# A change to a kernel

A Trainium2 kernel in raw Bass for eight cores. Each change is traced through the code before it is run; then its result is given, and at the end why.

## The inputs

From the reference program:

~~~python
kernel_name = 'mk_decoder_postln_d2_seqx_r4_b2a90a'
~~~

The reference program's inputs, by name, type and shape, before any split over the cores:

~~~text
x: float32 [4, 512, 256]
ctx_1024: float32 [4, 64, 256]
mask_Bx1xSxS2_bf0: bool [4, 1, 512, 64]
L0_attn_W_qkv: float32 [256, 768]
L0_attn_b_qkv: float32 [768]
L0_attn_W_out: float32 [256, 256]
L0_attn_b_out: float32 [256]
L0_xattn_Wq: float32 [256, 256]
L0_xattn_bq: float32 [256]
L0_xattn_Wk: float32 [256, 256]
L0_xattn_bk: float32 [256]
L0_xattn_Wv: float32 [256, 256]
L0_xattn_bv: float32 [256]
L0_xattn_Wo: float32 [256, 256]
L0_xattn_bo: float32 [256]
L0_ffn_routing_W: float32 [8, 256]
L0_ffn_expert_bias: float32 [8]
L0_ffn_sW1: float32 [256, 128]
L0_ffn_sb1: float32 [128]
L0_ffn_sW2: float32 [128, 256]
L0_ffn_sb2: float32 [256]
L0_ffn_rW1: float32 [8, 256, 128]
L0_ffn_rb1: float32 [8, 128]
L0_ffn_rW2: float32 [8, 128, 256]
L0_ffn_rb2: float32 [8, 256]
L1_attn_W: float32 [768, 256]
L1_attn_b: float32 [768]
L1_xattn_q_w: float32 [256, 256]
L1_xattn_q_b: float32 [256]
L1_xattn_k_w: float32 [256, 256]
L1_xattn_k_b: float32 [256]
L1_xattn_v_w: float32 [256, 256]
L1_xattn_v_b: float32 [256]
L1_xattn_o_w: float32 [256, 256]
L1_xattn_o_b: float32 [256]
L1_ffn_w_router: float32 [256, 8]
L1_ffn_w1: float32 [8, 256, 512]
L1_ffn_w3: float32 [8, 256, 512]
L1_ffn_w2: float32 [8, 512, 256]
L1_ffn_sw1: float32 [256, 512]
L1_ffn_sw3: float32 [256, 512]
L1_ffn_sw2: float32 [512, 256]
~~~

## The kernel

This version passes the check below. Parts that the changes do not touch are left out, as marked.

~~~python
from contextlib import ExitStack
import concourse.bass as bass
from concourse import mybir
F32 = mybir.dt.float32
F32R = mybir.dt.float32r
BF16 = mybir.dt.bfloat16
U8 = mybir.dt.uint8
U32 = mybir.dt.uint32
ALU = mybir.AluOpType
ACT = mybir.ActivationFunctionType
AX = mybir.AxisListType
P = 128
CORES = 8
B, S, D = 4, 512, 256
NT, KC = S // P, D // P
H, DH = 16, 16
SK = 64
# ... lines 18 to 21 left out
HT = S // H
NJ = HT * H // P
TR = HT // NJ
HALF = S // 2
HN = HALF // P
QW = 64
HPT = P // HT
GROUPS = NT * NJ
RING = 3
LEAD = NJ + 1
# ... lines 32 to 38 stand in the diff
CH = HB1 * (NE + 1)
NR, N13, N2, NM = 6, 4, 3, 3
GATES_AT = 6
AHEAD, BEHIND = 3, 3
W_COLS = {"a_q": 512, "a_kv": 1024,
# ... lines 44 to 58 left out
    return out, at
WO, W_ALL = offsets(W_COLS)
RO, R_ALL = offsets(ROW_COLS)
CO, C_ALL = offsets(COL_COLS)
KO, K_ALL = offsets(CONST_COLS)
# ... lines 64 to 77 stand in the diff
    for program in halves:
        next(program)
    for h in ORDER[engine]:
        next(halves[int(h)], None)
HALF_EVENTS = {
# ... lines 83 to 94 left out
    "pool_made": {"x_bias0": 1, "ln0_ep": 1, "ln0_rs": 1, "x_bias1": 1, "ln1_ep": 1, "ln1_rs": 1, "x_bias2": 1,
                  "g_p": 1, "ln2_ep": 1, "ln2_rs": 1},
}
HALF_DMAS = "x_in xt_in".split()
SEMS = """w_c w_c2 w_bc w_aq w_akv w_rows w_rows2 w_o w_b w_d ctx_in pen_in f0_in pen cast setup a_pad a_one a_bias dve_own0 dve_own1 dve_owna
# ... lines 100 to 109 stand in the diff
            return ctx.enter_context(nc.sbuf_tensor(name, shape, dt))
        W = sb("W", [P, W_ALL])
        BR = sb("BR", [P, R_ALL])
        BC = sb("BC", [P, C_ALL])
        K = sb("K", [P, K_ALL])
# ... lines 115 to 120 stand in the diff
        vb = [sb(f"vb{i}", [P, H // 2, 2, DH + 1]) for i in range(2)]
        mask8 = sb("mask8", [P, NT, SK], U8)
        pen = sb("pen", [P, NT, SK])
        raw13 = fbuf[:].rearrange("p a b -> p (a b)")[:, 0:NR * 512].rearrange("p (n b) -> p n b", b=512)
        raw2 = fbuf[:].rearrange("p a b -> p (a b)")[:, NR * 512:NR * 768].rearrange("p (n b) -> p n b", b=D)
        w13h, w13l = sb("w13h", [P, N13, 512], F32R), sb("w13l", [P, N13, 512], F32R)
        w2h, w2l = sb("w2h", [P, N2, D], F32R), sb("w2l", [P, N2, D], F32R)
        hmh, hml = sb("hmh", [P, NM, HALF], F32R), sb("hml", [P, NM, HALF], F32R)
        XTh, XTl = sb("XTh", [P, KC, HALF], F32R), sb("XTl", [P, KC, HALF], F32R)
        def both(name, shape, dt=F32):
            return [sb(f"{name}{h}", shape, dt) for h in range(2)]
        X, XT = both("X", [P, HN, D]), both("XT", [P, KC, HALF])
# ... lines 133 to 153 left out
        ex = [r[:].rearrange("p (j s) -> p j s", j=HN) for r in r_d]
# ... lines 155 to 166 left out
        nmax, rsum, rinv = both("nmax", [P, 2 * H]), both("rsum", [P, 2 * H]), both("rinv", [P, 2 * H])
# ... lines 168 to 171 left out
        qw = sb("qw", [P, KC, 2 * QW])
        qwa = sb("qwa", [P, 2, KC, QW])
        wmax = sb("wmax", [P, 8])
        otw = otok[0][:, 0, :]
        psum = ctx.enter_context(nc.psum_tensor("psum", [P, 8, 512], F32))
        bank = [psum[:, i, :] for i in range(8)]
# ... lines 178 to 200 left out
        def row(name):
            a, b = RO[name]
            return BR[:, a:b]
# ... lines 204 to 206 left out
        def const(name):
            a, b = KO[name]
            return K[:, a:b]
        ident = const("ident")
        class Own:
            def __init__(self, engine, sem):
                self.engine, self.sem, self.n = engine, sem, 0
            def mark(self, instruction):
                self.n += 1
                instruction.then_inc(self.sem, 1)
            def wait(self):
                self.engine.wait_ge(self.sem, self.n)
        with nc.Block() as block:
            @block.sync
            def _(sp):
                def load_first(c):
                    if c >= NR:
                        sp.wait_ge(s["f_13l"], c - NR + 1)
                    sp.dma_start(raw13[:, c % NR], experts[c, :, 0:512]).then_inc(f_w13[c % NR], 16)
                def load_second(c):
                    if c >= NR:
                        sp.wait_ge(s["f_2l"], c - NR + 1)
# ... lines 229 to 262 left out
                sp.wait_ge(s["f_ln"], HN)
                sp.dma_start(out.rearrange("(t p) d -> p t d", p=P), X[0][:]).then_inc(s["f_out"], 16)
                sp.wait_ge(s["f_out"], 16)
            @block.tensor
            def _(pe):
                mm, tr = nc.tensor.matmul, nc.tensor.transpose
                def feature_major(dst, wt, m0, rhs):
                    for k in range(KC):
                        last = mm(dst, wt[:, k, m0:m0 + P], rhs[:, k, :], start=(k == 0), stop=(k == KC - 1))
                    return last
                def token_major(dst, src, t, wt):
                    for k in range(KC):
                        last = mm(dst, src[:, k, t * P:(t + 1) * P], wt[:, k, :], start=(k == 0), stop=(k == KC - 1))
                    return last
# ... lines 277 to 283 stand in the diff
                    if n in (1, 2):
# ... lines 285 to 290 stand in the diff
                                    cols_ = (2 * i + blk + KC) * SK
                                    for k in range(KC):
                                        last = mm(bank[3][:, cols_:cols_ + SK], w(name)[:, k, blk * P:(blk + 1) * P],
                                                  cT[:, k, 0, :], start=(k == 0), stop=(k == KC - 1))
                        if n == 2:
# ... lines 296 to 302 stand in the diff
                                          start=(k == 0), stop=(k == KC - 1))
                        last.then_inc(s["c_v"], 1)
                def heads(i):
                    return slice(HT * i, HT * i + HT)
                def project_queries(t):
                    h, u = divmod(t, HN)
# ... lines 309 to 314 left out
                    else:
                        pe.wait_ge(s["a_qr"], 3)
# ... lines 317 to 334 left out
                def score(group_, i):
# ... lines 336 to 342 left out
                    elif n < 2:
                        pe.wait_ge(s["a_qr"], n + 1)
                    mm(bank[n % RING][:, 0:P * (g + 1)], Q2[t][heads(i), g * P:(g + 1) * P],
                       K2[t][heads(i), 0:P * (g + 1)], start=True, stop=True)
                def hide_later(group_, i):
                    g = group_ % NJ
                    n = HPT * group_ + SCORE_ORDER.index(i)
                    if n == 0:
                        pe.wait_ge(s["cast"], 2)
                    mm(bank[n % RING][:, P * g:P * (g + 1)], identb[:], causalb[:], start=False, stop=True,
                       skip_group_check=True).then_inc(s["a_s"], 1)
                def fill(n):
                    if n < HPT * GROUPS:
                        pe.wait_ge(s["a_mx"], n - RING + 1)
                        for _ in range(FILLERS):
                            mm(bank[n % RING][:, :], identb[:], causalb[:].unsqueeze(1).to_broadcast([P, 4, P]),
                               start=True, stop=True)
                def scores(group_):
                    for j in (0, 2):
# ... lines 362 to 364 left out
                            hide_later(group_, i)
                        if group_ == NJ:
                            fill(HPT * group_ + j + 2)
                def turn_maxima(t):
# ... lines 369 to 376 stand in the diff
                def shifted(t, kb_, i, fill_first=False):
                    m = HPT * (NJ * t + kb_) + i
                    if kb_ == 0 and i == 0:
                        pe.wait_ge(s["a_qm"], t + 1)
                    if m >= RING:
                        pe.wait_ge(s["a_ex"], m - RING + 1)
                    elif m == 0:
                        pe.wait_ge(s["a_v"], NT)
# ... lines 385 to 398 left out
                def turn_sums(t):
                    pe.wait_ge(s["a_sa"], t + 1)
                    if t == NT - 1:
                        pe.wait_ge(s["a_ex"], HPT * GROUPS)
                        to = bank[5]
                    else:
                        pe.wait_ge(s["a_qm"], t + 2)
                        if t == 0:
                            pe.wait_ge(s["c_vb"], 4)
# ... lines 408 to 427 left out
                def half(h):
# ... lines 429 to 439 left out
                    for t in range(HN):
# ... lines 441 to 444 left out
                        if t == 0 and h == 0:
                            pe.wait_ge(s["a_mx"], HPT * GROUPS)
# ... lines 447 to 451 left out
                    else:
                        pe.wait_ge(s["a_ot"], NT)
# ... lines 454 to 457 left out
                    for blk in range(KC):
                        if blk:
                            yield
                        feature_major(m_[blk][:, 0:HALF], w("x0_q"), blk * P, XT[h]).then_inc(g["x_q"], 1)
# ... lines 462 to 464 left out
                    for u in range(2 * HN):
                        t, k = divmod(u, 2)
                        for i in range(4):
                            last = mm(m_[i][:, u * P:(u + 1) * P], qT[h][32 * i:32 * i + 32, k, t * P:(t + 1) * P],
                                      kb[0][32 * i:32 * i + 32, k, 2 * i:2 * i + 2, :], start=(u == 0), stop=True,
                                      skip_group_check=True)
# ... lines 471 to 568 left out
                scores(1)
                project_keys(2)
                values(1)
                scores(2)
                project_queries(3)
# ... lines 574 to 583 stand in the diff
                    ahead = n + LEAD
                    for j in (0, 2):
                        for i in (j, j + 1):
                            shifted(t, kb_, i)
                            if ahead < GROUPS:
                                score(ahead, SCORE_ORDER[i])
                        if ahead < GROUPS:
                            for i in (j, j + 1):
                                hide_later(ahead, SCORE_ORDER[i])
                        if j == 0:
                            if n:
                                weighted(n - 1)
                            if kb_ == NJ - 1:
# ... lines 597 to 606 stand in the diff
                        mm(spare[:, :], identb[:], causalb[:].unsqueeze(1).to_broadcast([P, 4, P]), start=True, stop=True)
                for j in range(NT):
                    h, t = divmod(j, HN)
                    if j == 0:
                        for o in range(2):
# ... lines 612 to 620 left out
                for j in range(NT):
                    h, tk = divmod(j, HN)
                    pe.wait_ge(s["d_ex"], j + 1)
                    pe.wait_ge(s["d_vn"], j + 1)
                    for t in range(HN):
                        last = mm(bank[4][:, t * D:(t + 1) * D], ex[h][:, tk, t * P:(t + 1) * P], v_d[h][:, tk, :],
# ... lines 627 to 633 stand in the diff
                pe.wait_ge(s["xt4_a"], 1)
                for n, name in enumerate(("x1_q", "x1_qs")):
                    for blk in range(KC):
                        for k in range(KC):
                            last = mm(bank[6][:, (2 * n + blk) * QW:(2 * n + blk + 1) * QW],
# ... lines 639 to 648 stand in the diff
                for pr in range(4):
                    last = tr(bank[5][:, pr * P:(pr + 1) * P], pb[0][:, 0, pr * P:(pr + 1) * P], ident)
                last.then_inc(s["w_tp"], 1)
                pe.wait_ge(s["w_pt"], 1)
# ... lines 653 to 657 left out
                last.then_inc(s["w_pv"], 1)
                keep_warm(4)
                pe.wait_ge(s["w_on"], 1)
                for k in range(KC):
                    last = tr(bank[7][:, k * P:k * P + QW], otw[0:QW, k * P:(k + 1) * P], ident[0:QW, 0:QW])
                last.then_inc(s["w_op"], 1)
                pe.wait_ge(s["w_oa"], 1)
                for k in range(KC):
                    last = mm(bank[5][0:QW, 0:D], OT[0][:, k, 0:QW], w("x1_o")[:, k, :], start=(k == 0), stop=(k == KC - 1))
                last.then_inc(s["w_out"], 1)
                keep_warm(14)
                FH, FY = bank[2:6], bank[6:8]
                for t in range(HN):
                    pe.wait_ge(s["ln4_done"], t + 1)
# ... lines 672 to 677 stand in the diff
                    mm(dst, ll, rh, start=False, stop=False, skip_group_check=True)
                    return mm(dst, lh, rl, start=False, stop=stop, skip_group_check=True)
# ... lines 680 to 691 stand in the diff
                                             (w13h[:, k % N13, w_at], w13l[:, k % N13, w_at]),
                                             (XTh[:, kc, :], XTl[:, kc, :]), kc == 0, kc == KC - 1)
                        last.then_inc(s["f_h"], 1)
                    if k == 0:
# ... lines 696 to 702 left out
                    if k >= BEHIND:
                        c = k - BEHIND
                        e, hb = divmod(c, HB1)
                        pe.wait_ge(s["f_hl"], c + 1)
                        pe.wait_ge(s["f_2l"], c + 1)
                        if hb == 0 and e == 1:
                            pe.wait_ge(s["q_ls"], 1)
                        if hb == 0 and e >= 2:
                            pe.wait_ge(s["f_ev"], e - 1)
# ... lines 712 to 715 left out
                        last.then_inc(s["f_y"], 1)
            @block.scalar
            def _(act):
                A = nc.scalar.activation
                def key_side(t):
                    act.wait_ge(s["a_kt"], t + 1)
                    A(K2[t], KT[t], ACT.Identity, bias=const("kones"), scale=const("krows")).then_inc(s["a_k2"], 1)
                def value_side(t):
                    act.wait_ge(s["a_vt"], t + 1)
                    act.wait_ge(s["a_one"], NT)
# ... lines 726 to 736 left out
                def turned_sums(t):
                    act.wait_ge(s["a_sp"], t + 1)
                    src = bank[5 if t == NT - 1 else 3][:, P:(KC + 1) * P].rearrange("p (k s) -> p k s", k=KC)
                    A(XT[t // HN][:, :, (t % HN) * P:(t % HN + 1) * P], src, ACT.Copy).then_inc(s["a_sat"], 1)
                def half(h):
                    m_, g = M[h], group[h]
                    def turned(dst, ps, done):
                        act.wait_ge(*at(h, ps))
                        A(dst[:, 0, :], m_[2][:, 0:HALF], ACT.Copy).then_inc(g[done], 1)
                    if h == 1:
                        for m in range(HPT * (GROUPS - NJ), HPT * GROUPS):
                            yield
                            exponent(m)
                            if m == HPT * (GROUPS - 1) - 1:
                                yield
                                turned_sums(NT - 2)
                        yield
                        turned_sums(NT - 1)
                    yield
# ... lines 756 to 762 stand in the diff
                    for u in range(2 * HN + 1):
                        if u < 2 * HN:
                            yield
                            act.wait_ge(*at(h, "x_sub", u + 1))
                            if u >= 2:
                                act.wait_ge(*at(h, "x_tp", u - 1))
                            A(pb[h][:, u % 2, :], sc[h][:, u, :, :].rearrange("p a b -> p (a b)"), ACT.Exp)\
                                .then_inc(g["x_ex"], 1)
                        if u >= 1:
# ... lines 772 to 776 left out
                            A(ptb[h][:, b_ % 2, :], m_[b_ % 2][:, :], ACT.Copy).then_inc(g["x_pt"], 1)
# ... lines 778 to 781 left out
                    for e in range(NE + 1):
# ... lines 783 to 789 left out
                        if e == 0:
                            yield
                            act.wait_ge(*at(h, "g_a"))
                            A(ga[h][:, 1], ga[h][:, 0], ACT.Exp).then_inc(g["g_e"], 1)
                            yield
                            act.wait_ge(*at(h, "g_b1"))
                            A(ga[h][:, 4], ga[h][:, 2], ACT.Ln).then_inc(g["g_l"], 1)
                    yield
                    turned(XT[h], "xt3_ps", "xt3_a")
                    for blk in range(KC):
                        yield
                        act.wait_ge(*at(h, "d_qk", KC))
                        A(qT[h][:, blk, :], m_[0][:, blk * HALF:(blk + 1) * HALF], ACT.Identity,
                          bias=col("d_q")[:, blk:blk + 1], scale=1.0 / D).then_inc(g["d_q"], 1)
# ... lines 804 to 812 left out
                value_side(NT - 1)
                for n in range(GROUPS - NJ):
                    for i in range(HPT):
                        exponent(HPT * n + i)
# ... lines 817 to 827 stand in the diff
                        act.wait_ge(s["f_h"], c - N13 + 1)
                    A(w13h[:, c % N13], raw13[:, c % NR], ACT.Copy).then_inc(s["f_13h"], 1)
                def split_second(c):
                    act.wait_ge(f_w2[c % NR], 16 * (c // NR + 1))
                    if c >= N2:
                        act.wait_ge(s["f_y"], c - N2 + 1)
# ... lines 834 to 839 stand in the diff
                act.wait_ge(s["w_sub"], 1)
                A(pb[0][:, 0, :], sc[0][:, 0, :, :].rearrange("p a b -> p (a b)"), ACT.Exp).then_inc(s["w_ex"], 1)
                act.wait_ge(s["w_tp"], 1)
                A(ptb[0][:, 0, :], bank[5][:, :], ACT.Copy).then_inc(s["w_pt"], 1)
                act.wait_ge(s["w_op"], 1)
                A(OT[0][:, :, 0:QW], bank[7][:, 0:KC * P].rearrange("p (k q) -> p k q", k=KC)[:, :, 0:QW], ACT.Copy)\
                    .then_inc(s["w_oa"], 1)
                act.wait_ge(s["q_tp"], 1)
                A(XTh[:, 0, :], bank[0][:, 0:HALF], ACT.Copy).then_inc(s["q_xh"], 1)
                A(XT[0][:, 0, :], bank[0][:, 0:HALF], ACT.Copy).then_inc(s["q_ta"], 1)
                for k in range(CH + 1):
                    if k < CH:
                        act.wait_ge(s["f_h"], k + 1)
                        if k >= 2:
                            act.wait_ge(s["f_m"], k - 1)
                        A(hsF[:, k % 2, :], bank[2 + k % 4][:, 0:HALF], ACT.Tanh, scale=0.5).then_inc(s["f_s"], 1)
                    if k >= 1:
                        c = k - 1
                        act.wait_ge(s["f_m"], c + 1)
                        if c >= NM:
                            act.wait_ge(s["f_y"], c - NM + 1)
                        A(hmh[:, c % NM, :], hmF[:, c % NM, :], ACT.Copy).then_inc(s["f_hh"], 1)
                    if k == GATES_AT:
                        act.wait_ge(s["q_a"], 1)
                        A(ga[0][:, 1, :, 0:1], ga[0][:, 0, :, 0:1], ACT.Exp).then_inc(s["q_e"], 1)
# ... lines 865 to 869 left out
            def _(pool):
                expo = const("expo")
                nought = pool.to_reg(0.0)
                def query_side(t):
                    pool.wait_ge(s["a_qr"], t + 1)
                    pool.tensor_tensor(Q2[t], QR[t % 2], qside[:], ALU.add).then_inc(s["a_q2"], 1)
                def keys_and_values(t):
                    pool.wait_ge(s["a_kr"], t + 1)
                    pool.tensor_tensor(KT[t].rearrange("p (r c) -> p r c", c=H), KR[t % 2].rearrange("p (r c) -> p r c", c=H),
                                       col("a_kv").unsqueeze(1).to_broadcast([P, HT, H]), ALU.add).then_inc(s["a_kt"], 1)
                def keep(n):
                    for i in range(0, HPT, 2):
                        pool.wait_ge(s["a_ex"], HPT * n + i + 2)
# ... lines 883 to 885 left out
                def half(h):
                    g = group[h]
                    def rsqrt(st):
                        pool.wait_ge(*at(h, f"ln{st}_ag"))
                        pool.tensor_scalar(veps[h][:], mv[h][:, :, 1], EPS, None, ALU.add).then_inc(g[f"ln{st}_ep"], 1)
                        pool.wait_ge(*at(h, f"ln{st}_ep"))
                        pool.tensor_tensor(rstd[h][:], veps[h][:], expo[:, 0:HN], ALU.pow).then_inc(g[f"ln{st}_rs"], 1)
# ... lines 893 to 920 left out
                def rsqrt(st):
                    pool.wait_ge(s[f"ln{st}_ag"], HN)
                    pool.tensor_scalar(veps[0][:], mv[0][:, :, 1], EPS, None, ALU.add).then_inc(s[f"ln{st}_ep"], 1)
                    pool.wait_ge(s[f"ln{st}_ep"], 1)
                    pool.tensor_tensor(rstd[0][:], veps[0][:], expo[:, 0:HN], ALU.pow).then_inc(s[f"ln{st}_rs"], 1)
# ... lines 926 to 937 left out
                for n in range(GROUPS - NJ):
                    keep(n)
                    if n == 3:
                        pool.wait_ge(s["w_c2"], 16)
                        pool.wait_ge(s["c_kc"], 4)
                        pool.tensor_tensor(kr[:, 2], kr[:, 0], kr[:, 1], ALU.add).then_inc(s["c_kc"], 1)
                    if n in (NJ, NJ + 1):
                        blk = n - NJ
                        pool.wait_ge(s["c_kc"], 5)
                        pool.tensor_tensor(kb[1][:, blk], kr[:, 2, blk].unsqueeze(1).to_broadcast([P, 8, SK]),
# ... lines 948 to 967 stand in the diff
                        rest_of_first(c)
                    if c > AHEAD:
                        rest_of_second(c - AHEAD - 1)
                rsqrt(5)
            @block.vector
            def _(v):
# ... lines 974 to 1002 left out
                def context(n):
                    blkmask = const("blk").unsqueeze(2).to_broadcast([P, 8, SK])
                    def keys(i, blk):
                        return bank[3][:, (2 * i + blk + KC) * SK:(2 * i + blk + KC + 1) * SK]
                    if n == 0:
                        v.wait_ge(s["c_tp"], 1)
                        V.tensor_copy(cT[:], bank[3][:, 6 * SK:8 * SK].rearrange("p (k n) -> p k n", k=KC)
                                      .unsqueeze(2).to_broadcast([P, KC, 2, SK])).then_inc(s["c_ct"], 1)
                    if n == 2:
                        v.wait_ge(s["w_c2"], 16)
                        v.wait_ge(s["c_k"], 1)
                        rk = const("ropek")
                        for blk in range(KC):
                            V.scalar_tensor_tensor(kr[:, 0, blk], keys(1, blk), col("x1_k")[:, blk:blk + 1], rk[:, 0:SK],
                                                   ALU.add, ALU.mult).then_inc(s["c_kc"], 1)
                            V.scalar_tensor_tensor(kr[:, 1, blk], keys(2, blk), col("x1_ks")[:, blk:blk + 1],
                                                   rk[:, SK:2 * SK], ALU.add, ALU.mult).then_inc(s["c_kc"], 1)
                    if n == 3:
                        for blk in range(KC):
                            V.scalar_tensor_tensor(kb[0][:, blk], keys(0, blk).unsqueeze(1).to_broadcast([P, 8, SK]),
                                                   col("x0_k")[:, blk:blk + 1], blkmask, ALU.add, ALU.mult)\
                                .then_inc(s["c_kb0"], 1)
                    if n == NJ:
                        v.wait_ge(s["c_v"], 1)
                        v.wait_ge(s["w_rows"], 16)
                        v.wait_ge(s["setup"], 2)
                        for i in range(2):
                            for part in range(2):
                                rows_ = slice(SK * part, SK * part + SK)
                                src = bank[3][rows_, i * D:(i + 1) * D].rearrange("p (a b e) -> p a b e", b=2, e=DH)
                                bias = row(f"x{i}_v")[rows_].rearrange("p (a b e) -> p a b e", b=2, e=DH)
                                V.tensor_tensor(vb[i][rows_, :, part, 0:DH], src[:, :, part, :], bias[:, :, part, :], ALU.add)\
                                    .then_inc(s["c_vb"], 1)
                def prepare():
                    v.wait_ge(s["w_bc"], 16)
                    V.tensor_scalar_mul(col("x0_q"), col("x0_q"), SCALE_X).then_inc(s["cast"], 1)
                    V.tensor_scalar_mul(col("d_q"), col("d_q"), 1.0 / D).then_inc(s["cast"], 1)
                    V.tensor_scalar_mul(col("f0_b1h"), col("f0_b1"), 0.5).then_inc(s["cast"], 1)
# ... lines 1041 to 1045 left out
                def turn_queries(t):
# ... lines 1047 to 1051 left out
                    V.transpose(QR[t % 2].rearrange("p (r c) -> p c r", c=H), bank[Q_BANK[t]][:, :]).then_inc(s["a_qr"], 1)
# ... lines 1053 to 1066 left out
                def put_maxima(t):
                    v.wait_ge(s["a_nt"], t + 1)
                    rows_ = Q2[t].rearrange("p (g s) -> p g s", g=NJ)
                    V.tensor_tensor(rows_, rows_, bank[3][:, 0:P].unsqueeze(1).to_broadcast([P, NJ, P]), ALU.mult)\
                        .then_inc(s["a_qm"], 1)
# ... lines 1072 to 1075 left out
                def attended_out(t):
# ... lines 1077 to 1080 left out
                    V.tensor_tensor(SA[t % 2][:].rearrange("p (c e) -> p c e", e=DH), OTM[t % 2][:, :, 0:DH],
                                    over.to_broadcast([P, H, DH]), ALU.mult).then_inc(s["a_sa"], 1)
                attn_own = Own(v, s["dve_owna"])
                def half(h):
                    m_, g = M[h], group[h]
                    own = Own(v, s[f"dve_own{h}"])
                    def turned(dst, ps, done):
                        v.wait_ge(*at(h, ps))
                        V.tensor_copy(dst[:, 1, :], m_[3][:, 0:HALF]).then_inc(g[done], 1)
                    def add_result(done, bias):
                        v.wait_ge(*at(h, done))
                        v.wait_ge(*at(h, bias))
# ... lines 1093 to 1137 left out
                    for t in range(HN):
# ... lines 1139 to 1144 left out
                        V.tensor_tensor(otok[h][:, t, :].rearrange("p (h e) -> p h e", e=DH), sums[:, :, 0:DH],
                                        over.to_broadcast([P, H, DH]), ALU.mult).then_inc(g["x_on"], 1)
# ... lines 1147 to 1158 left out
                    V.tensor_tensor(lg[h][:], m_[0][:, 0:HN * NE].rearrange("p (t e) -> p t e", e=NE),
                                    row("f0_r").unsqueeze(1).to_broadcast([P, HN, NE]), ALU.add).then_inc(g["g_ls"], 1)
# ... lines 1161 to 1164 left out
                    def gate():
# ... lines 1166 to 1168 left out
                        V.tensor_scalar(G[:, 2], G[:, 1], 1.0, None, ALU.add).then_inc(g["g_b1"], 1)
# ... lines 1170 to 1186 left out
                        V.scalar_tensor_tensor(G[:, 5], lg[h][:], 0.0, G[:, 6], ALU.max, ALU.add).then_inc(g["g_c"], 1)
# ... lines 1188 to 1209 left out
                    for e in range(NE + 2):
                        if e <= NE:
                            yield
                            v.wait_ge(*at(h, "e_s", e + 1))
                            V.scalar_tensor_tensor(hx[h][:, e % 2, :], ht[h][:, e % 2, :], 1.0, hx[h][:, e % 2, :],
                                                   ALU.add, ALU.mult).then_inc(g["e_u"], 1)
# ... lines 1216 to 1225 left out
                    V.tensor_copy(cmbT[h][:], m_[1][0:NE, 0:HALF]).then_inc(g["e_ct"], 1)
# ... lines 1227 to 1234 left out
                    for blk in range(KC):
                        yield
                        v.wait_ge(*at(h, "d_qk", 2 * KC))
                        V.tensor_scalar(kT[h][:, blk, :], m_[1][:, blk * HALF:(blk + 1) * HALF], col("d_k")[:, blk:blk + 1],
                                        None, ALU.add).then_inc(g["d_k"], 1)
                    yield
                    v.wait_ge(*at(h, "d_v"))
                    V.tensor_tensor(v_d[h][:], m_[2][:, :].rearrange("p (t d) -> p t d", t=HN),
                                    row("d_v").unsqueeze(1).to_broadcast([P, HN, D]), ALU.add).then_inc(g["d_va"], 1)
# ... lines 1244 to 1249 left out
                v.memset(qw[:], 0.0).then_inc(s["setup"], 1)
                for t in range(2):
                    turn_queries(t)
                    turn_keys(t)
                    if t == 0:
                        v.wait_ge(s["w_c"], 16)
                        V.tensor_copy(identb[:], ident).then_inc(s["cast"], 1)
                        V.tensor_copy(causalb[:], const("later")).then_inc(s["cast"], 1)
                maxima(0)
                turn_queries(2)
                maxima(1)
                turn_keys(2)
                maxima(2)
# ... lines 1263 to 1270 stand in the diff
                    if kb_ == 1 and t:
                        attended_in(t - 1)
                    if ahead < GROUPS:
                        maxima(ahead, 0, 2)
                    if kb_ == 1 and t:
                        attended_out(t - 1)
                    if kb_ == NJ - 1:
# ... lines 1278 to 1285 stand in the diff
                    h, t = divmod(j, HN)
                    v.wait_ge(s["d_ex"], j + 1)
                    own.mark(V.reciprocal(rinv[0][:, j:j + 1], rsum[0][:, j:j + 1]))
                    v.wait_ge(*at(h, "d_va"))
# ... lines 1290 to 1292 left out
                for j in range(NT + 2):
                    if j < NT:
                        v.wait_ge(s["d_s"], j + 1)
                        V.tensor_reduce(nmax[0][:, j:j + 1], bank[j][:, :], AX.X, ALU.max, negate=True).then_inc(s["d_mx"], 1)
# ... lines 1297 to 1307 left out
                v.wait_ge(s["w_q"], 1)
                rq = const("ropeq")
                for n, name in enumerate(("x1_q", "x1_qs")):
                    for blk in range(KC):
                        own.mark(V.scalar_tensor_tensor(qwa[:, n, blk, :], bank[6][:, (2 * n + blk) * QW:(2 * n + blk + 1) * QW],
                                                        col(name)[:, blk:blk + 1], rq[:, n * QW:(n + 1) * QW],
                                                        ALU.add, ALU.mult))
                own.wait()
                for blk in range(KC):
                    V.tensor_tensor(qw[:, blk, blk * QW:(blk + 1) * QW], qwa[:, 0, blk, :], qwa[:, 1, blk, :], ALU.add)\
# ... lines 1318 to 1329 stand in the diff
                own.mark(V.reciprocal(over, sums[:, :, DH:DH + 1]))
                own.wait()
                V.tensor_tensor(otw[0:QW, :].rearrange("p (h e) -> p h e", e=DH), sums[:, :, 0:DH],
                                over.to_broadcast([QW, H, DH]), ALU.mult).then_inc(s["w_on"], 1)
                v.wait_ge(s["w_out"], 1)
                v.wait_ge(s["x1_bias"], 1)
# ... lines 1336 to 1347 stand in the diff
                    v.wait_ge(s["q_lg"], 1)
                    V.tensor_copy(lg[0][:], bank[7][:, 0:HN * NE].rearrange("p (t e) -> p t e", e=NE)).then_inc(s["q_ls"], 1)
                    yield
                    v.wait_ge(s["q_ls"], 1)
                    yield from pick(0, own)
                    V.tensor_tensor(G[:, 0, :, 0:1], top[0][:, :, 1:2], top[0][:, :, 0:1], ALU.subtract).then_inc(s["q_a"], 1)
# ... lines 1354 to 1370 left out
                def evacuate(e):
                    y = bank[6 + e % 2]
                    v.wait_ge(s["f_y"], HB1 * (e + 1))
                    if e >= 1:
                        v.wait_ge(s["f_ev"], e)
# ... lines 1376 to 1382 left out
                    last.then_inc(s["f_ev"], 1)
                def rest_of_hidden(c):
                    v.wait_ge(s["f_hh"], c + 1)
                    V.tensor_tensor(hml[:, c % NM, :], hmF[:, c % NM, :], hmh[:, c % NM, :].bitcast(F32), ALU.subtract)\
                        .then_inc(s["f_hl"], 1)
                gate = gates()
                for k in range(CH):
                    h13 = bank[2 + k % 4]
                    v.wait_ge(s["f_s"], k + 1)
# ... lines 1392 to 1396 left out
                    if k >= NM:
                        v.wait_ge(s["f_hh"], k - NM + 1)
                        v.wait_ge(s["f_hl"], k - NM + 1)
                    V.tensor_tensor(hmF[:, k % NM, :], h13[:, HALF:S], hsF[:, k % 2, :], ALU.mult).then_inc(s["f_m"], 1)
# ... lines 1401 to 1405 left out
                v.wait_ge(s["f_ev"], NE + 1)
# ... lines 1407 to 1455 left out
    own = [list(range(c * reach // 2, (c + 1) * reach // 2)) +
           list(range(reach + c * (blocks - reach) // 2, reach + (c + 1) * (blocks - reach) // 2)) for c in range(2)]
# ... lines 1458 to 1499 left out
~~~

## The check

Each version is built for the chip and then run in the instruction-level simulator with its race detector on. The run must end, and the outputs must be finite and agree with the reference within bounds. A version can fail by a data race, a semaphore race, a deadlock, NaN or inf, wrong values, a read of memory that it has not written, or a refusal by the build. The simulator fills memory that was never written with NaN and refuses most reads of bytes that still belong to an earlier tile. The race detector takes semaphore waits and drains, with what follows from them, as order. Queue order serves between TensorE's matmuls and transposes, except in the row-tile case below; on another engine it does not order a compute instruction's write after an earlier compute instruction's read, whatever the distance. It also counts as data races, when nothing orders them, two engines on one PSUM bank and 32-partition quadrant, reads included; two matmuls from different row tiles of one tiling mode into one bank and quadrant; and two Pool instructions in which different Q7 cores both read or both write the same 16 partitions, the cores being counted from each operand's start partition. A wait on an engine's compute instruction covers its earlier compute instructions. Most reads of SBUF or PSUM bytes last written under another tensor's name are refused, padding included.

## Change 1, to the kernel above

~~~diff
--- before.py
+++ after.py
@@ -32,7 +32,6 @@
 SCORE_ORDER = (2, 3, 0, 1)
 Q_BANK = (0, 1, 3, 3)
 FILLERS = 1
-CONTEXT_AT = (0, 1, 2, NJ)
 SCALE_A = float(2 * D) ** -0.5
 SCALE_X = float(DH) ** -0.5
 GONE = -3e38
@@ -64,14 +63,14 @@
 K_FIRST = KO["window"][0]
 ORDER = {
     "pe": (
-          "0101111111111111111101110010111010011001000001111111010100100000010010010100010100111111101111101110"
-          "01000111111"),
+          "0111110111111111111101110010111010100000010100111111011001001000001010110100011101111101011010111101"
+          "00001011111"),
     "act": (
-          "111111111111111011001000100011000111111110100000001001111001111111000111"),
+          "111111111111111011001001000010010011111111000100001011110011011111000111"),
     "pool": (
-          "001110111100011101"),
+          "010110111100011101"),
     "dve": (
-          "00100100001010010011110101101010101000010000100010100010111001001001111111101101110111100101111"),
+          "01000100001010010000111010111101010010000100010001100111101000111101111101010110110110110010111"),
 }
 def interleave(engine, half):
     halves = [half(0), half(1)]
@@ -100,10 +99,10 @@
 a_tq a_tkv a_qr a_kr a_q2 a_kt a_k2 a_vt a_v a_s a_mx a_nt a_qm a_st a_ex a_keep a_pv a_ot a_sa a_sp a_sat
 c_tp c_ct c_k c_v c_kb0 c_kc c_kb1 c_vb
 d_s d_mx d_ex d_vn d_out ln3_ag ln3_ep ln3_rs ln3_done dve_own
-xt4_ps xt4_a x1_bias w_q w_qt w_s w_sm w_sub w_ex w_tp w_pt w_pv w_on w_op w_oa w_out
+xt4_ps xt4_a x1_bias w_q w_qt w_s w_sub w_ex w_tp w_pt w_pv w_on w_op w_oa w_out
 ln4_ag ln4_ep ln4_rs ln4_done
 q_tp q_ta q_tv q_lg q_ls q_a q_e q_cmb
-q_xh q_xl f_13h f_13l f_2h f_2l f_h f_s f_m f_hh f_hl f_y f_ev ln5_ag ln5_ep ln5_rs f_ln f_out""".split()
+q_xh q_xl q_xh1 q_xl1 f_13h f_13l f_2h f_2l f_h f_s f_m f_hh f_hl f_y f_ev ln5_ag ln5_ep ln5_rs f_ln f_out""".split()
 def decoder(nc, x, ctx_in, mask, weights, rows, cols, consts, b2rows, xt, f0, experts, out):
     with ExitStack() as ctx:
         def sb(name, shape, dt=F32):
@@ -115,6 +114,7 @@
         b2 = sb("b2", [NE, D])
         identb = sb("identb", [P, P], BF16)
         causalb = sb("causalb", [P, P], BF16)
+        windowb = sb("windowb", [P, SK], BF16)
         fbuf = sb("fbuf", [P, NE + 1, 512])
         cT = sb("cT", [P, KC, 2, SK])
         kb = [sb(f"kb{i}", [P, KC, 8, SK]) for i in range(2)]
@@ -277,7 +277,7 @@
                 def context(n):
                     if n == 0:
                         pe.wait_ge(s["ctx_in"], 16)
-                        pe.wait_ge(s["a_qm"], 1)
+                        pe.wait_ge(s["a_qr"], NT)
                         for k in range(KC):
                             last = tr(bank[3][:, (6 + k) * SK:(7 + k) * SK], ctok[:, k * P:(k + 1) * P], ident[0:SK, 0:SK])
                         last.then_inc(s["c_tp"], 1)
@@ -285,6 +285,7 @@
                         if n == 1:
                             pe.wait_ge(s["c_ct"], 1)
                             pe.wait_ge(s["w_b"], 16)
+                            pe.wait_ge(s["a_qm"], 1)
                         for i, name in enumerate(("x0_k", "x1_k", "x1_ks")):
                             if (i == 0) == (n == 1):
                                 for blk in range(KC):
@@ -296,7 +297,7 @@
                             last.then_inc(s["c_k"], 1)
                     if n == NJ:
                         pe.wait_ge(s["c_kb0"], KC)
-                        pe.wait_ge(s["a_qm"], 2)
+                        pe.wait_ge(s["c_kc"], 4)
                         for i in range(2):
                             for k in range(KC):
                                 last = mm(bank[3][:, i * D:(i + 1) * D], cT[:, k, :, :], w(f"x{i}_v")[:, k, :],
@@ -369,8 +370,9 @@
                     pe.wait_ge(s["a_mx"], HPT * NJ * (t + 1))
                     if t == 0:
                         pe.wait_ge(s["a_qr"], NT)
+                        pe.wait_ge(s["c_ct"], 1)
                     elif t == 1:
-                        pe.wait_ge(s["c_kc"], 4)
+                        pe.wait_ge(s["c_vb"], 4)
                     else:
                         pe.wait_ge(s["a_sat"], t - 1)
                     tr(bank[3][:, 0:P], nm[t % 2][:], ident).then_inc(s["a_nt"], 1)
@@ -574,10 +576,13 @@
                 project_keys(3)
                 scores(3)
                 values(2)
+                context(0)
                 for n in range(HPT * NJ, HPT * NJ + 3):
                     fill(n)
                 turn_maxima(0)
                 scores(4)
+                context(1)
+                context(2)
                 values(3)
                 for n in range(GROUPS - NJ):
                     t, kb_ = divmod(n, NJ)
@@ -597,10 +602,9 @@
                                 turn_maxima(t + 1)
                             if kb_ == 2 and t:
                                 turn_sums(t - 1)
-                        if j == 2 and n in CONTEXT_AT:
-                            context(n)
-                        else:
-                            fill(HPT * ahead + j + 2)
+                        fill(HPT * ahead + j + 2)
+                        if j == 2 and n == 1:
+                            context(NJ)
                 interleave("pe", half)
                 def keep_warm(n, spare=bank[3]):
                     for _ in range(n):
@@ -627,7 +631,7 @@
                                   start=(j == 0 and t == 0), stop=(j == NT - 1), skip_group_check=True)
                 last.then_inc(s["d_out"], 1)
                 keep_warm(16)
-                pe.wait_ge(s["ln3_done"], HN)
+                pe.wait_ge(s["ln3_done"], 1)
                 for k in range(KC):
                     last = tr(bank[5][:, k * P:k * P + QW], X[0][0:QW, 0, k * P:(k + 1) * P], ident[0:QW, 0:QW])
                 last.then_inc(s["xt4_ps"], 1)
@@ -639,10 +643,11 @@
                                       w(name)[:, k, blk * P:(blk + 1) * P], XT[0][:, k, 0:QW],
                                       start=(k == 0), stop=(k == KC - 1))
                 last.then_inc(s["w_q"], 1)
+                mm(bank[7][:, :], identb[:], windowb[:].unsqueeze(1).to_broadcast([P, 8, SK]), start=True, stop=False)
                 keep_warm(6)
                 pe.wait_ge(s["w_qt"], 2)
                 for k in range(KC):
-                    last = mm(bank[7][:, :], qw[:, k, :], kb[1][:, k, :, :], start=(k == 0), stop=(k == KC - 1))
+                    last = mm(bank[7][:, :], qw[:, k, :], kb[1][:, k, :, :], start=False, stop=(k == KC - 1))
                 last.then_inc(s["w_s"], 1)
                 keep_warm(12)
                 pe.wait_ge(s["w_ex"], 1)
@@ -672,6 +677,21 @@
                     for k in range(KC):
                         last = tr(bank[k][:, t * P:(t + 1) * P], X[0][:, t, k * P:(k + 1) * P], ident)
                 last.then_inc(s["q_tp"], 1)
+                def first_chunk():
+                    for n in range(2):
+                        dst = FH[0][:, n * HALF:(n + 1) * HALF]
+                        for kc in range(KC):
+                            w_at = slice((2 * n + kc) * P, (2 * n + kc + 1) * P)
+                            if n == 0:
+                                pe.wait_ge(s["q_xh" if kc == 0 else "q_xh1"], 1)
+                            mm(dst, w13h[:, 0, w_at], XTh[:, kc, :], start=(kc == 0), stop=False, skip_group_check=True)
+                            mm(dst, w13l[:, 0, w_at], XTh[:, kc, :], start=False, stop=False, skip_group_check=True)
+                        for kc in (1, 0):
+                            w_at = slice((2 * n + kc) * P, (2 * n + kc + 1) * P)
+                            if n == 0:
+                                pe.wait_ge(s["q_xl1" if kc else "q_xl"], 1)
+                            last = mm(dst, w13h[:, 0, w_at], XTl[:, kc, :], start=False, stop=(kc == 0), skip_group_check=True)
+                    return last
                 def split(dst, lhs, rhs, start, stop):
                     (lh, ll), (rh, rl) = lhs, rhs
                     mm(dst, lh, rh, start=start, stop=False, skip_group_check=True)
@@ -680,12 +700,11 @@
                 for k in range(CH + BEHIND):
                     if k < CH:
                         pe.wait_ge(s["f_13l"], k + 1)
-                        if k == 0:
-                            pe.wait_ge(s["q_xh"], KC)
-                            pe.wait_ge(s["q_xl"], KC)
                         if k >= 4:
                             pe.wait_ge(s["f_m"], k - 3)
-                        for n in range(2):
+                        if k == 0:
+                            last = first_chunk()
+                        for n in range(2 if k else 0):
                             for kc in range(KC):
                                 w_at = slice((2 * n + kc) * P, (2 * n + kc + 1) * P)
                                 last = split(FH[k % 4][:, n * HALF:(n + 1) * HALF],
@@ -756,7 +775,7 @@
                     turned(XT[h], "xt1_ps", "xt1_a")
                     for blk in range(KC):
                         yield
-                        act.wait_ge(s["cast"], 5)
+                        act.wait_ge(s["cast"], 6)
                         act.wait_ge(*at(h, "x_q", blk + 1))
                         A(qT[h][:, blk, :], m_[blk][:, 0:HALF], ACT.Identity, bias=col("x0_q")[:, blk:blk + 1],
                           scale=SCALE_X).then_inc(g["x_qt"], 1)
@@ -817,11 +836,6 @@
                         if i == 2 and n % NJ == 2 and n > NJ:
                             turned_sums(n // NJ - 1)
                 interleave("act", half)
-                for j in range(NT):
-                    h, t = divmod(j, HN)
-                    act.wait_ge(s["d_mx"], j + 1)
-                    A(ex[h][:, t, :], bank[j][:, :], ACT.Exp, bias=nmax[0][:, j:j + 1],
-                      accum_out=rsum[0][:, j:j + 1]).then_inc(s["d_ex"], 1)
                 def split_first(c):
                     act.wait_ge(f_w13[c % NR], 16 * (c // NR + 1))
                     if c >= N13:
@@ -834,6 +848,11 @@
                     A(w2h[:, c % N2], raw2[:, c % NR], ACT.Copy).then_inc(s["f_2h"], 1)
                 for c in range(AHEAD):
                     split_first(c)
+                for j in range(NT):
+                    h, t = divmod(j, HN)
+                    act.wait_ge(s["d_mx"], j + 1)
+                    A(ex[h][:, t, :], bank[j][:, :], ACT.Exp, bias=nmax[0][:, j:j + 1],
+                      accum_out=rsum[0][:, j:j + 1]).then_inc(s["d_ex"], 1)
                 act.wait_ge(s["xt4_ps"], 1)
                 A(XT[0][:, :, 0:QW], bank[5][:, 0:KC * P].rearrange("p (k q) -> p k q", k=KC)[:, :, 0:QW], ACT.Copy)\
                     .then_inc(s["xt4_a"], 1)
@@ -948,20 +967,21 @@
                                            const("blk").unsqueeze(2).to_broadcast([P, 8, SK]), ALU.mult)\
                             .then_inc(s["c_kb1"], 1)
                 interleave("pool", half)
-                rsqrt(3)
-                pool.wait_ge(s["xt4_ps"], 1)
-                pool.tensor_tensor(X[0][:], X[0][:], row("x1_o").unsqueeze(1).to_broadcast([P, HN, D]), ALU.add)\
-                    .then_inc(s["x1_bias"], 1)
                 def rest_of_first(c):
                     pool.wait_ge(s["f_13h"], c + 1)
                     pool.tensor_tensor(w13l[:, c % N13], raw13[:, c % NR], w13h[:, c % N13].bitcast(F32), ALU.subtract)\
                         .then_inc(s["f_13l"], 1)
+                for c in range(AHEAD):
+                    rest_of_first(c)
+                rsqrt(3)
+                pool.wait_ge(s["xt4_ps"], 1)
+                pool.wait_ge(s["ln3_done"], HN)
+                pool.tensor_tensor(X[0][:], X[0][:], row("x1_o").unsqueeze(1).to_broadcast([P, HN, D]), ALU.add)\
+                    .then_inc(s["x1_bias"], 1)
                 def rest_of_second(c):
                     pool.wait_ge(s["f_2h"], c + 1)
                     pool.tensor_tensor(w2l[:, c % N2], raw2[:, c % NR], w2h[:, c % N2].bitcast(F32), ALU.subtract)\
                         .then_inc(s["f_2l"], 1)
-                for c in range(AHEAD):
-                    rest_of_first(c)
                 rsqrt(4)
                 for c in range(AHEAD, CH + AHEAD + 1):
                     if c < CH:
@@ -1263,8 +1283,11 @@
                 turn_queries(3)
                 turn_keys(3)
                 maxima(3)
+                context(0)
                 put_maxima(0)
                 maxima(4)
+                context(2)
+                context(3)
                 for n in range(GROUPS - NJ):
                     t, kb_ = divmod(n, NJ)
                     ahead = n + LEAD
@@ -1278,8 +1301,10 @@
                         put_maxima(t + 1)
                     if ahead < GROUPS:
                         maxima(ahead, 2, HPT)
-                    context(n)
+                    if n == 1:
+                        context(NJ)
                 v.wait_ge(s["w_c2"], 16)
+                V.tensor_copy(windowb[:], const("window")).then_inc(s["cast"], 1)
                 interleave("dve", half)
                 own = Own(v, s["dve_own"])
                 def over_sum(j):
@@ -1318,12 +1343,10 @@
                         .then_inc(s["w_qt"], 1)
                 cur = sc[0][:, 0]
                 v.wait_ge(s["w_s"], 1)
-                V.tensor_tensor(cur, bank[7][:, :].rearrange("p (h k) -> p h k", k=SK),
-                                const("window").unsqueeze(1).to_broadcast([P, 8, SK]), ALU.add).then_inc(s["w_sm"], 1)
-                v.wait_ge(s["w_sm"], 1)
-                own.mark(V.tensor_reduce(wmax[:], cur, AX.X, ALU.max))
+                scored = bank[7][:, :].rearrange("p (h k) -> p h k", k=SK)
+                own.mark(V.tensor_reduce(wmax[:], scored, AX.X, ALU.max))
                 own.wait()
-                V.tensor_tensor(cur, cur, wmax[:].unsqueeze(2).to_broadcast([P, 8, SK]), ALU.subtract).then_inc(s["w_sub"], 1)
+                V.tensor_tensor(cur, scored, wmax[:].unsqueeze(2).to_broadcast([P, 8, SK]), ALU.subtract).then_inc(s["w_sub"], 1)
                 v.wait_ge(s["w_pv"], 1)
                 sums = bank[6][0:QW, 0:H * (DH + 1)].rearrange("p (h e) -> p h e", e=DH + 1)
                 over = rinv[0][0:QW, 0:H].unsqueeze(2)
@@ -1336,12 +1359,14 @@
                 own.mark(V.tensor_tensor(X[0][0:QW, 0, :], bank[5][0:QW, 0:D], X[0][0:QW, 0, :], ALU.add))
                 layernorm(4, "ln4_done")
                 v.wait_ge(s["q_tp"], 1)
-                V.tensor_copy(XTh[:, 1, :], bank[1][:, 0:HALF]).then_inc(s["q_xh"], 1)
-                v.wait_ge(s["q_xh"], KC)
+                V.tensor_copy(XTh[:, 1, :], bank[1][:, 0:HALF]).then_inc(s["q_xh1"], 1)
+                v.wait_ge(s["q_xh1"], 1)
+                V.tensor_tensor(XTl[:, 1, :], bank[1][:, 0:HALF], XTh[:, 1, :].bitcast(F32), ALU.subtract)\
+                    .then_inc(s["q_xl1"], 1)
+                v.wait_ge(s["q_xh"], 1)
                 v.wait_ge(s["q_ta"], 1)
-                for k in range(KC):
-                    V.tensor_tensor(XTl[:, k, :], bank[k][:, 0:HALF], XTh[:, k, :].bitcast(F32), ALU.subtract)\
-                        .then_inc(s["q_xl"], 1)
+                V.tensor_tensor(XTl[:, 0, :], bank[0][:, 0:HALF], XTh[:, 0, :].bitcast(F32), ALU.subtract)\
+                    .then_inc(s["q_xl"], 1)
                 V.tensor_copy(XT[0][:, 1, :], bank[1][:, 0:HALF]).then_inc(s["q_tv"], 1)
                 def gates():
                     G = ga[0]
~~~

### Trace

1. The diff, hunk by hunk:
 - `CONTEXT_AT` goes.
 - All four `ORDER` strings change (half programs).
 - `SEMS` loses `w_sm` and gains `q_xh1`, `q_xl1`.
 - `windowb` [128,64] bf16 is added, 128 bytes per partition.
 - PE `context`: waits for n=0, 1 and NJ change (bank 3, `a_qr`, `a_qm`, `c_kc`).
 - `turn_maxima`: `c_ct` added for t=0; `c_vb` replaces `c_kc` for t=1.
 - PE calls `context(0..2)` before the loop and `context(NJ)` at n=1; `fill` runs every trip.
 - The `ln3_done` wait drops to 1 (bank 5, `X[0]`).
 - The window mask is a matmul into bank 7; score matmuls use start=False.
 - `first_chunk` replaces chunk 0's loop (bank 2, XTh, XTl).
 - ACT `cast` wait goes 5 to 6; `split_first` moves before the `d_ex` exponents.
 - Pool: `rest_of_first` moves before `rsqrt(3)`; an `ln3_done` wait of HN is added.
 - DVE: contexts move, `windowb` is copied, the window add is removed, XTh/XTl are reordered.

2. Names. `CONTEXT_AT` had one printed reader, and that line is deleted. Both `w_sm` uses in the printed code are deleted. `q_xh1` and `q_xl1` are in `SEMS`. `windowb` comes from `sb`, as `identb` does.

3. ORDER counts. A missing 0 or 1 would silently drop the end of a half, since `interleave` only does `next` per digit.
 - PE: ones in the first 20 digits are 18 and 18; the next 14 digits agree; the last 66 of line one hold 34 before and 35 after; line two holds 7 and 6. Both total the same, with equal lengths.
 - ACT: after the common 23 digits, 27 ones before and 27 after in 49 digits.
 - Pool: 11 and 11 in 18 digits.
 - DVE: 48 and 48 in 95 digits.
 No half loses a step. Whether the new cross-engine order has a cycle depends on half bodies partly left out.

4. Constants: HT=32, NJ=4, HPT=4, GROUPS=16, LEAD=5. PE `context(0)` writes bank 3 columns 384..511 after `a_qr >= 4`. Queries 2 and 3 use bank 3 (`Q_BANK`), and DVE's `V.transpose(...).then_inc(s["a_qr"])` reads them, so both reads are finished. Then `turn_maxima(0)` waits `c_ct >= 1`, the DVE copy out of bank 3, before writing columns 0..127. No PE write meets a DVE read there.

5. Can this deadlock? DVE order: `maxima(3)`, `context(0)`, `put_maxima(0)`, `maxima(4)`, `context(2)`, `context(3)`. PE order: `scores(3)`, `values(2)`, `context(0)`, fills 16..18, `turn_maxima(0)`, `scores(4)`, `context(1)`, `context(2)`. The fills need `a_mx` 14, 15, 16, all from `maxima(3)`, which DVE runs first. `c_tp` comes before the fills. `scores(4)` has fills 18 and 20, needing `a_mx` 16 and 18, the latter from `maxima(4)`, which follows `put_maxima(0)`, fed by `turn_maxima(0)`. `c_k` follows. No cycle. `w_b`, `w_c2` and `ctx_in` are DMAs whose issue lines are left out.

6. `context(1)` writes columns 128..255 after `c_ct`, `w_b` and `a_qm >= 1`; put_maxima's read is over. `context(2)` writes 256..511, over the transposes that `c_ct` already released. Each group ends before the next start, and start clears bits, not data. DVE `context(2)` waits `c_k`, raised after the last of these matmuls; `context(3)` follows it.

7. `context(NJ)` at n=1 rewrites all 512 columns of bank 3. It waits `c_kb0 >= 2` and `c_kc >= 4`; all DVE bank reads are covered. Is the dropped `a_qm >= 2` missed? `turn_maxima(1)` now runs later, at n=3, so there is nothing to protect. It waits `c_vb >= 4`, the DVE value reads. `turn_sums(0)` at n=6 waits `a_qm >= 2` and `c_vb >= 4`. The pool's fifth `c_kc` increment follows a wait for 4, so the count is unambiguous.

8. Extra fills. n=0: `fill(24)` waits `a_mx >= 22`, so score 21 in bank 0 is read. n=1: `fill(28)` waits 26, within `maxima(6,2,4)`, which DVE issues before its `context(NJ)`. At ahead=15, j=2 gives 64, which fails `n < 64`. Scores restart the bank with start=True. `c_v` needs nothing from DVE after that point.

9. `windowb`. DVE waits `w_c2`, copies `const("window")`, raises `cast`. Printed cast marks: identb, causalb, three in `prepare`, and this one, six. ACT's wait for 6 sits in the halves, and DVE copies before its `interleave`. PE has no `cast` wait for this copy before the new matmul; is that a race? PE waited `ln3_done >= 1`, raised later on DVE, which covers earlier DVE instructions. Closed.

10. Bank 7: `mm(bank[7][:, :], identb, windowb..., start=True, stop=False)` gives out[m, 64h+k] = window[m,k], the same layout as the removed add. The operand is 8×64=512 columns, one bank, both inputs bf16. `keep_warm` writes bank 3, leaving bank 7's bits; the Trainium skill's PSUM page says clearing covers only the written bank. The later start=False matmuls add. Earlier bank 7 readers on ACT precede `xt4_a`, DVE's precede `ln3_done`. bf16 rounding alters a large masking number only relatively; even -3e38 stays finite in bf16, and 0×finite is 0.

11. DVE reduces from bank 7 to `wmax`, waits on its own mark, then subtracts with one PSUM and one SBUF input, within the limit the PSUM page gives. PE next writes bank 7 after `w_on`, after these reads.

12. `ln3_done >= 1`: PE reads `X[0][0:64, 0]`, tile 0. The layernorm body is left out, but PE's `ln4_done, t + 1` reads show one increment per tile. Pool rewrites both tiles, and it now waits `ln3_done >= HN` as well as `xt4_ps`. DVE's earlier bank 5 reads and the residual's bank 4 read precede the statistics for both tiles.

13. ACT's early `split_first(0..2)` wait for `f_w13` only; N13=4, so no slot is reused. `f_w13` being issued without needing `d_ex` rests on SP lines left out; raw13 lies in fbuf, so the natural guard is the end of the half reads. Pool then waits `f_13h` 1..3, which ACT raises before the exponents; `rsqrt(3)` follows. No printed cycle.

14. `first_chunk`: per n, h·XTh0 (start), l·XTh0, h·XTh1, l·XTh1, h·XTl1, h·XTl0 (stop): the same six products as `split` twice. Waits: `q_xh`, `q_xh1`, `q_xl1`, `q_xl`, each 1, each with one producer. n=1's start clears bits in bank 2 but n=0 is complete. DVE's XTl0 waits `q_xh` and `q_ta`, so both ACT reads of bank 0 are over before DVE reads it. Bank 1 is read by DVE alone.

15. Weighing. No printed line gives a fault. The riskiest new access is PE's read of `windowb` without a `cast` wait for its copy, closed by `pe.wait_ge(s["ln3_done"], 1)`. What remains is the new half order and the unprinted SP waits. The forecast is a pass.

Verdict before the run: it passes the check (chance of passing: 84 in 100).

### Result

The version passed the check. It also gave the right result on a Trainium2 chip.

## Why change 1 passed

A near version deadlocked:

~~~text
DeadlockException: Deadlock detected!
simulate(): machine quiescent with 5 timeline(s) still parked — deadlock:
  Core 0: PE waits for ACT, ACT waits for PE.
  Core 0: PE is stuck at I-796 (EventSemaphore, just before kernel.py:273): act_copied0 (Sem216) is 0 and must be >= 1. ACT I-2293 (Activation, kernel.py:762) would add 1, but comes 5 instructions after I-2288, where ACT is stuck; 13 more instructions would add to it.
  Core 0: ACT is stuck at I-2288 (EventSemaphore, just before kernel.py:752): a_st (Sem135) is 63 and must be >= 64. PE I-803 (Matmult, kernel.py:390) would add 1, but comes 7 instructions after I-796, where PE is stuck.
[cut]
~~~

From that version to this one (the hunks that bear on the fault; 9 others are left out):

~~~diff
--- before.py
+++ after.py
@@ -65,13 +64,12 @@
 ORDER = {
     "pe": (
-          "0110111111111111111101100100101110001011100000000010111111010100100000010010110101111001001011011110"
-          "11110100001011111"),
+          "0111110111111111111101110010111010100000010100111111011001001000001010110100011101111101011010111101"
+          "00001011111"),
     "act": (
-          "111111111111111111000111000000001011111110100000001011110110101111000111"),
+          "111111111111111011001001000010010011111111000100001011110011011111000111"),
     "pool": (
-          "010111101100011101"),
+          "010110111100011101"),
     "dve": (
-          "0010000010000101100000000111101010110100101000010000100010100111110011111001001011011110110110110010"
-          "111"),
+          "01000100001010010000111010111101010010000100010001100111101000111101111101010110110110110010111"),
 }
 def interleave(engine, half):
~~~

The easiest place to break is the order of half steps in `ORDER`. In ACT's half 1 each digit runs one step: digits 1 to 12 are exponents 48 to 59, digit 13 is `turned_sums(NT - 2)`, and 14 and 15 are exponents 60 and 61. The string here opens with 15 ones and a 0. So ACT does half 0's `turned(XT[h], "xt1_ps", "xt1_a")` before exponents 62 and 63.

The near string opens with 18 ones. ACT therefore needs exponent 63 before any half 0 step. The message shows it parked on `a_st` 63, wanting 64, with the `act_copied0` increment later in its queue. PE is parked on `act_copied0`, 7 instructions ahead of the matmul that gives the 64th `a_st`.

Its PE string takes the second half 0 step at digit 4 ("0110"). Here that step is at digit 7 ("0111110"), after five half 1 steps; what counts is the fourth half 0 step, which waits for `act_copied0`: it is at digit 24 after 20 half 1 steps there and at digit 25 after 21 here, so PE likely issues the last shifted score first; that half body is left out. ACT's 15-one prefix also lets it answer PE with `a_st` at 63. The rule comes from the code and the message: each engine's queue is in order, so two waits must not each precede the other's producer.

The trace in hindsight. The forecast was right, but the deciding risk was not closed. Step 3 recounted the digits correctly, which shows that no half loses steps; it left the cross-engine order open ("depends on half bodies partly left out"), and the near version failed exactly there. ACT's part could be traced from its printed yields.

Step 8 is false in "`fill(28)` waits 26, within `maxima(6,2,4)`". Groups 0 to 5 give 24 counts, so 26 is reached by `maxima(6, 0, 2)`; the wait still closes.

Steps 5, 12, 13 and 15 rested partly on left-out lines: the DMA issue, the layernorm body and SP's waits. The pass settles these doubts and the half order for the simulator; the chip run also gave the right result.

To carry over. When a change reorders the interleaved steps of several engines, number each generator's steps by its yields and check that every cross-engine wait has its producer earlier in the other queue; equal digit counts do not show this.
